# A change to a kernel

A Trainium2 kernel in Tile for eight cores. Each change is traced through the code before it is run; then its result is given, and at the end why.

## The inputs

From the reference program:

~~~python
kernel_name = 'mk_cond_seq_d2_seqx_r4_787b85'
~~~

The reference program's inputs, by name, type and shape, before any split over the cores:

~~~text
x: bfloat16 [2, 1024, 288]
cond_1152: bfloat16 [2, 288]
L0_cond_W_qkv: bfloat16 [288, 864]
L0_cond_b_qkv: bfloat16 [864]
L0_cond_W_proj: bfloat16 [288, 288]
L0_cond_b_proj: bfloat16 [288]
L0_cond_W_fc1: bfloat16 [288, 1152]
L0_cond_b_fc1: bfloat16 [1152]
L0_cond_W_fc2: bfloat16 [1152, 288]
L0_cond_b_fc2: bfloat16 [288]
L0_cond_W_ada: bfloat16 [288, 1728]
L0_cond_b_ada: bfloat16 [1728]
L1_cond_w_adaln: bfloat16 [288, 1728]
L1_cond_b_adaln: bfloat16 [1728]
L1_cond_w_qkv: bfloat16 [288, 864]
L1_cond_b_qkv: bfloat16 [864]
L1_cond_w_proj: bfloat16 [288, 288]
L1_cond_b_proj: bfloat16 [288]
L1_cond_w_gate: bfloat16 [288, 4]
L1_cond_w1: bfloat16 [4, 288, 1152]
L1_cond_b1: bfloat16 [4, 1152]
L1_cond_w2: bfloat16 [4, 1152, 288]
L1_cond_b2: bfloat16 [4, 288]
~~~

## The kernel

This version passes the check below.

~~~python
import concourse.bass as bass
import concourse.tile as tile
from concourse import mybir
from concourse.libnrt import PhysicalAddress, logical_to_physical_core_id
from concourse.masks import make_identity
F32 = mybir.dt.float32
F16 = mybir.dt.float16
BF16 = mybir.dt.bfloat16
ACTF = mybir.ActivationFunctionType
OP = mybir.AluOpType
AX = mybir.AxisListType
PSUM = bass.MemoryType.PSUM
SHIFT = 30.0
DEN_MIN, DEN_MAX = 1e-28, 1e30
QS = 18 ** -0.5
KV_V = 512
KV_W = 512 + 304
GELU = ACTF.Gelu_apprx_tanh
GELU_C = 0.7978845608028654
def input_shard_spec():
    return {"x": ("core_a", ("core_b", "hbm"), None), "cond_1152": ("core_a", None)}
def chip_peers(arm):
    node = arm.node_id_4
    base = arm.logical % 128 - arm.logical % 8
    addr = [PhysicalAddress.from_phys(logical_to_physical_core_id(base + r, node, trn_type="TRN2"))
            for r in range(8)]
    return arm.logical % 8, addr
def kk(k):
    return 97 if k == 2 else 96
def kernel(tc, ins, outs):
    nc = tc.nc
    with tc.tile_pool(name="w", bufs=1) as W, tc.tile_pool(name="act", bufs=1) as A, \
            tc.tile_pool(name="tmp", bufs=3) as T, \
            tc.tile_pool(name="ps_s", bufs=2, space=PSUM) as PS, \
            tc.tile_pool(name="ps_o", bufs=1, space=PSUM) as PO, \
            tc.tile_pool(name="ps_m", bufs=2, space=PSUM) as PM:
        with tc.manual_schedule(engines={mybir.EngineType.PE, mybir.EngineType.Activation, mybir.EngineType.DVE,
                                        mybir.EngineType.Pool}):
            Kernel(tc, nc, ins, outs[0], W, A, T, PS, PO, PM).run()
class Kernel:
    def __init__(self, tc, nc, ins, out, W, A, T, PS, PO, PM):
        self.tc, self.nc, self.ins, self.out = tc, nc, ins, out
        self.W, self.A, self.T, self.PS, self.PO, self.PM = W, A, T, PS, PO, PM
        self.gate_dep = None
        self.last_gelu = None
    def mps(self, dt=F32, n=512):
        return self.PM.tile([128, n], dt, name="ps_m", tag="m")
    def order(self, later, earlier, sync=False):
        self.tc.add_manual_dep(
            later.ins, earlier.ins.name,
            mybir.DependencyInfo(mybir.DependencyClass.Sync if sync else mybir.DependencyClass.NoSync,
                                 mybir.DependencyReason.DATA), reason="order")
    def dma(self, eng, out, in_):
        d = eng.dma_start(out=out, in_=in_)
        if self.gate_dep is not None:
            self.order(d, self.gate_dep, sync=True)
        return d
    def load_aug(self, eng, name, w, b, n, tag=None):
        t = self.W.tile([97, 3, n], BF16, name=name, tag=tag or name)
        self.dma(eng, t[0:96, :, :], w.rearrange("(k p) n -> p k n", p=96))
        self.dma(eng, t[96:97, 2, :], b)
        return t
    def load_qkv(self, l, w, b, engs):
        wr = w.rearrange("(k p) n -> p k n", p=96)
        with self.nc.allow_non_contiguous_dma(reason="16 short runs per bias row"):
            for i in range(2):
                self.dma(engs[1], self.wqk[l][96:97, 2, i, :, :].rearrange("p q (h d) -> p (q h) d", d=32)[:, :, 0:18],
                         b[None, 288 * i:288 * (i + 1)].rearrange("o (h d) -> o h d", d=18))
        self.dma(engs[0], self.qkv_w[l][0:96, :, 0:576], wr[:, :, 0:576])
        self.dma(engs[0], self.qkv_w[l][0:96, :, 576:864], wr[:, :, 576:864])
        self.dma(engs[1], self.qkv_w[l][96:97, 2, 576:864], b[None, 576:864])
    def clear_qk(self, l, eng):
        w = self.wqk[l]
        eng.memset(w[96:97, 2], 0.0)
        for i, v in enumerate((-SHIFT / QS, 1.0)):
            eng.memset(w[96:97, 2, i, :, :].rearrange("p q (h d) -> p (q h) d", d=32)[:, :, 18:19], v)
        eng.memset(w[0:96], 0.0)
    def pad_qk(self, l, engs, parts=(0, 1)):
        w, src = self.wqk[l], self.qkv_w[l]
        for n, (i, q) in enumerate((i, q) for i in parts for q in range(4)):
            engs[n % len(engs)].tensor_copy(
                w[0:96, :, i, q, :].rearrange("p k (h d) -> p k h d", d=32)[:, :, :, 0:18],
                src[0:96, :, i * 288 + q * 72:i * 288 + (q + 1) * 72].rearrange("p k (h d) -> p k h d", d=18))
    def act_set_exp(self):
        p = self.nc.scalar.preload_act_table_set("exp_and_others")
        if self.last_gelu is not None:
            self.order(p, self.last_gelu)
    def ln_stats(self, src):
        nc, T = self.nc, self.T
        st = T.tile([128, 6], F32, name="st", tag="st")
        mv = T.tile([128, 2], F32, name="mv", tag="mv")
        rs = T.tile([128, 1], F32, name="rs", tag="rs")
        nc.vector.bn_stats(st[:], src)
        nc.vector.bn_aggr(mv[:], st[:])
        nc.vector.tensor_scalar(rs[:], mv[:, 1:2], 1e-6, None, OP.add)
        nc.gpsimd.tensor_tensor(rs[:], rs[:], self.mhalf[:], OP.pow)
        return mv, rs
    def ln_stats2(self, x):
        nc, T = self.nc, self.T
        st = T.tile([128, 2, 6], F32, name="st2", tag="st2", bufs=1)
        mv = T.tile([128, 2, 2], F32, name="mv2", tag="mv2", bufs=1)
        rs = T.tile([128, 2], F32, name="rs2", tag="rs2", bufs=1)
        for t in range(2):
            nc.vector.bn_stats(st[:, t, :], x[:, t, :])
        for t in range(2):
            nc.vector.bn_aggr(mv[:, t, :], st[:, t, :])
        nc.vector.tensor_scalar(rs[:], mv[:, :, 1], 1e-6, None, OP.add)
        nc.gpsimd.tensor_tensor(rs[:], rs[:], self.mhalf[:].to_broadcast([128, 2]), OP.pow)
        return [(mv[:, t, :], rs[:, t:t + 1]) for t in range(2)]
    def ln_apply(self, src, xh, mr):
        return self.nc.vector.tensor_scalar(xh, src, mr[0][:, 0:1], mr[1][:], OP.subtract, OP.mult)
    def transposes(self, xh):
        ps = self.PM.tile([96, 3, 128], F16, name="ps_t", tag="m")
        for c in range(3):
            self.nc.tensor.transpose(ps[:, c, :], xh[:, c * 96:(c + 1) * 96], self.ident[:])
        return ps
    def modulate(self, ps, hT, ss, o, act_help):
        nc = self.nc
        for c in range(3):
            if act_help:
                nc.scalar.activation(hT[0:96, c, :], ps[:, c, :], ACTF.Identity,
                                     bias=ss[:, o + c:o + c + 1], scale=ss[:, o + 3 + c:o + 4 + c])
            else:
                nc.vector.tensor_scalar(hT[0:96, c, :], ps[:, c, :],
                                        ss[:, o + 3 + c:o + 4 + c], ss[:, o + c:o + c + 1], OP.mult, OP.add)
    def warm(self, n, pool=None, tag=None):
        ps = pool.tile([128, 512], F32, name="warm", tag=tag) if pool else self.mps()
        for _ in range(n):
            self.nc.tensor.matmul(ps[:], lhsT=self.zero[:, 0:128], rhs=self.zero[:], start=True, stop=True)
    def new_hT(self, name):
        t = self.A.tile([97, 3, 128], F16, name=name)
        self.nc.gpsimd.memset(t[96:97, 2, :], 1.0)
        return t
    def ada_cols(self, l, o, first=False):
        nc = self.nc
        w = self.ada_w[l]
        ss = self.ss[l]
        ps = self.PS.tile([128, 1024], F32, name="s_ps", tag="s") if first else self.mps()
        for jj in range(2):
            j = jj + o // 2
            for c in range(3):
                for k in range(3):
                    nc.tensor.matmul(ps[:, jj * 3 + c:jj * 3 + c + 1],
                                     lhsT=w[0:kk(k), k, j * 288 + c * 96:j * 288 + c * 96 + 128],
                                     rhs=self.sc[0:kk(k), k:k + 1], start=(k == 0), stop=(k == 2))
        nc.vector.tensor_copy(ss[:, o:o + 3], ps[0:96, 0:3])
        nc.vector.tensor_scalar(ss[:, o + 3:o + 6], ps[0:96, 3:6], 1.0, None, OP.add)
    def ada_gate(self, l, j, dt=F32):
        nc = self.nc
        ps = self.PS.tile([128, 512], F32, name="s_ps", tag="s") if (l, j) == (1, 5) else self.mps()
        for k in range(3):
            nc.tensor.matmul(ps[:, 0:288], lhsT=self.scb[0:kk(k), k, :],
                             rhs=self.ada_w[l][0:kk(k), k, j * 288:(j + 1) * 288], start=(k == 0), stop=(k == 2))
        gt = self.W.tile([128, 288], dt, name="g%d_%d" % (l, j), tag="g%d%d" % (l, j))
        nc.vector.tensor_copy(gt[:], ps[:, 0:288])
        return gt
    def k_proj(self, l, t, hT, engs, pool=None, tag=None):
        nc = self.nc
        for p, e in enumerate(engs):
            n = 4 // len(engs)
            ps = pool.tile([128, 512], F32, name="k_ps", tag=tag) if pool else self.mps()
            for k in range(3):
                for i in range(n):
                    nc.tensor.matmul(ps[:, i * 128:(i + 1) * 128], lhsT=self.wqk[l][0:kk(k), k, 1, n * p + i, :],
                                     rhs=hT[0:kk(k), k, :], start=(k == 0 and i == 0), stop=(k == 2),
                                     skip_group_check=True)
            dst = self.kv[l][t][0][:, p * n * 128:(p + 1) * n * 128]
            if e is nc.scalar:
                nc.scalar.copy(dst, ps[:, 0:128 * n])
            else:
                nc.vector.tensor_copy(dst, ps[:, 0:128 * n])
    def v_proj(self, l, t, hT):
        nc = self.nc
        ps = self.mps()
        for k in range(3):
            nc.tensor.matmul(ps[:, 0:288], lhsT=hT[0:kk(k), k, :], rhs=self.qkv_w[l][0:kk(k), k, 576:864],
                             start=(k == 0), stop=(k == 2))
        nc.vector.tensor_copy(self.kv[l][t][0][:, KV_V:].rearrange("p (h d) -> p h d", d=19)[:, :, 0:18],
                              ps[:, 0:288].rearrange("p (h d) -> p h d", d=18))
    def q_proj(self, l, t, hT, act, wide=False, parts=(0, 1)):
        nc = self.nc
        for p in parts:
            ps = self.PS.tile([128, 1024], F32, name="q_ps", tag="s") if wide else self.mps()
            for k in range(3):
                for i in range(2):
                    nc.tensor.matmul(ps[:, i * 128:(i + 1) * 128], lhsT=self.wqk[l][0:kk(k), k, 0, 2 * p + i, :],
                                     rhs=hT[0:kk(k), k, :], start=(k == 0 and i == 0), stop=(k == 2),
                                     skip_group_check=True)
            for j in range(4):
                r = slice(32 * j, 32 * j + 32)
                dst, src = self.qm[t][r, j, 2 * p:2 * p + 2, :], ps[r, 0:256].rearrange("p (q n) -> p q n", n=128)
                if p in act:
                    nc.scalar.copy(dst, src)
                else:
                    nc.vector.tensor_copy(dst, src)
    def exchange(self, l, ts):
        tc = self.tc
        recv = [self.kv[l][t][j] for j in range(1, 4) for t in ts]
        with tc.collective(replica_groups=[list(range(8))], shared_outs=[t[:] for t in recv], sems=4) as cc:
            passed = cc.remote_sem_update_broadcast(cc.sems[3]).ins
            for arm in tc.SwitchCoreId([mybir.EngineType.Pool], n=512):
                r, addr = chip_peers(arm)
                for j in range(1, 4):
                    pa = addr[r - r % 4 + (r - j) % 4]
                    for t in ts:
                        cc.remote_dma(self.kv[l][t][j][:], self.kv[l][t][0][:], remote_sem=cc.sems[j - 1],
                                      pid=pa.pnc, routing_id=pa.rid, dma_engine_mask=0xffff)
            for j in range(1, 4):
                cc.wait_inc(cc.sems[j - 1], 16 * len(ts), acquire=[self.kv[l][t][j][:] for t in ts])
            cc.wait_inc(cc.sems[3], passed.remote_sem_inc(), acquire=[self.kv[l][ts[-1]][3][:]])
    def S(self, u):
        nc = self.nc
        l, qt, halves = self.units[u]
        sp = self.PS.tile([128, 2, 512], F32, name="s_ps", tag="s")
        for i, (q, (j, kt)) in enumerate(halves):
            nc.tensor.matmul(sp[:, i, :], lhsT=self.kv[l][kt][j][:, q * 128:(q + 1) * 128],
                             rhs=self.qm[qt][:, :, q, :], start=True, stop=True)
        pt = self.T.tile([128, 2, 512], BF16, name="pt", tag="pt", bufs=3)
        nc.scalar.activation(pt[:], sp[:], ACTF.Exp, scale=QS)
        self.pts[u] = pt
    def PV(self, u):
        nc = self.nc
        l, qt, halves = self.units[u]
        pt = self.pts.pop(u)
        n = self.seen.get((l, qt), 0)
        if n == 0:
            self.o_ps[l, qt] = self.PO.tile([128, 512], F32, name="o_ps%d" % qt, tag="o%d" % qt)
        o = self.o_ps[l, qt]
        last = None
        for i, (q, (j, kt)) in enumerate(halves):
            for jh in range(4):
                h = 4 * q + jh
                last = nc.tensor.matmul(
                    o[:, h * 19:(h + 1) * 19], lhsT=pt[:, i, jh * 128:(jh + 1) * 128],
                    rhs=self.kv[l][kt][j][:, KV_V + h * 19:KV_V + (h + 1) * 19],
                    start=(n == 0 and jh == 0 and i == 0), stop=(n == 15), skip_group_check=True)
        self.seen[l, qt] = n + 1
        return last
    def range_check(self, l, t):
        nc, T = self.nc, self.T
        den = self.o_ps[l, t][:, 0:304].rearrange("p (h d) -> p h d", d=19)[:, :, 18]
        low = T.tile([128, 16], F32, name="low", tag="low", bufs=2)
        good = T.tile([128, 16], F32, name="good", tag="good", bufs=2)
        cnt = T.tile([128, 1], F16, name="cntg", tag="cntg", bufs=2)
        nc.vector.tensor_scalar(low[:], den, DEN_MIN, None, OP.is_ge)
        nc.vector.scalar_tensor_tensor(good[:], den, DEN_MAX, low[:], OP.is_le, OP.mult)
        with nc.allow_low_precision(reason="a count of at most 16 is exact in fp16"):
            nc.vector.tensor_reduce(cnt[:], good[:], AX.X, OP.add)
        return cnt
    def range_flag(self, cnt):
        nc = self.nc
        ps = self.mps()
        nc.tensor.matmul(ps[:, 0:1], lhsT=self.ones[:], rhs=cnt[:], start=True, stop=True)
        flag = self.T.tile([1, 1], mybir.dt.int32, name="flag", tag="flag", bufs=2)
        nc.vector.tensor_scalar(flag[:], ps[0:1, 0:1], 2047.5, None, OP.is_lt)
        return flag
    def true_max_attention(self, l, t):
        tc, nc, T = self.tc, self.nc, self.T
        o = self.o_ps[l, t]
        sp = self.PS.tile([128, 8, 128], F32, name="s_ps", tag="s")
        pT = self.PM.tile([128, 1024], BF16, name="ps_t", tag="m")
        buf = T.tile([128, 36 * 128], BF16, name="hmall", tag="hmall", bufs=2)
        mx = T.tile([128, 2], F32, name="mx", tag="mx", bufs=1)
        pf, pf2 = buf[:, 0:1024], buf[:, 1024:2048]
        qmf = self.qm[t][:].rearrange("p j q n -> p (j q n)")
        pe, dve, act = self.sems[l, t]
        with tc.tile_critical(name="true_max_%d_%d" % (l, t), sync_engine=mybir.EngineType.PE, no_gpsimd_drain=True):
            E = mybir.EngineType
            engs = [E.PE, E.DVE, E.Activation]
            nc.tensor.matmul(o[:, 0:304], lhsT=self.zero[:, 0:128], rhs=self.zero[:, 0:304],
                             start=True, stop=True, skip_group_check=True)
            with nc.Fori(0, 4, engines=engs) as q, nc.Fori(0, 4, engines=engs) as jh:
                n = q * 4 + jh
                nc.tensor.wait_ge(act, n)
                for i in range(8):
                    mm = nc.tensor.matmul(sp[:, i, :], lhsT=qmf[:, bass.ds((jh * 4 + q) * 128, 128)],
                                          rhs=self.kv[l][i % 2][i // 2][:, bass.ds(q * 128, 128)],
                                          start=(i % 4 == 0), stop=True, skip_group_check=True)
                mm.then_inc(pe, 1)
                nc.vector.wait_ge(pe, n * 3 + 1)
                nc.vector.tensor_reduce(mx[:, 0:1], sp[:], AX.XY, OP.max).then_inc(dve, 1)
                nc.vector.wait_ge(dve, n * 3 + 1)
                nc.vector.tensor_scalar(mx[:, 1:2], mx[:, 0:1], -QS, None, OP.mult).then_inc(dve, 1)
                nc.scalar.wait_ge(dve, n * 3 + 2)
                nc.scalar.activation(pf, sp[:].rearrange("p i n -> p (i n)"), ACTF.Exp, bias=mx[:, 1:2],
                                     scale=QS).then_inc(act, 1)
                nc.tensor.wait_ge(act, n + 1)
                for i in range(8):
                    mm = nc.tensor.transpose(pT[:, i * 128:(i + 1) * 128], pf[:, i * 128:(i + 1) * 128],
                                             self.ident_b[:])
                mm.then_inc(pe, 1)
                nc.vector.wait_ge(pe, n * 3 + 2)
                nc.vector.tensor_copy(pf2, pT[:]).then_inc(dve, 1)
                nc.tensor.wait_ge(dve, n * 3 + 3)
                for i in range(8):
                    mm = nc.tensor.matmul(o[:, bass.ds(n * 19, 19)], lhsT=pf2[:, i * 128:(i + 1) * 128],
                                          rhs=self.kv[l][i % 2][i // 2][:, bass.ds(n * 19 + KV_V, 19)],
                                          start=False, stop=(i == 7), skip_group_check=True)
                mm.then_inc(pe, 1)
    def attn_out(self, l, t, xres, xo, wp):
        nc = self.nc
        osb = self.T.tile([128, 288], F16, name="osb", tag="osb", bufs=2)
        rec = self.T.tile([128, 16], F32, name="rec", tag="rec")
        oT = self.oT[l][t]
        def normalize():
            ov = self.o_ps[l, t][:, 0:304].rearrange("p (h d) -> p h d", d=19)
            nc.vector.reciprocal(rec[:], ov[:, :, 18])
            nc.vector.tensor_tensor(osb[:].rearrange("p (h d) -> p h d", d=18), ov[:, :, 0:18],
                                    rec[:, :, None].to_broadcast([128, 16, 18]), OP.mult)
        def o_transpose():
            nc.vector.tensor_copy(oT[0:96, :, :], self.transposes(osb))
        def project():
            ps = self.mps()
            for k in range(3):
                nc.tensor.matmul(ps[:, 0:288], lhsT=oT[0:kk(k), k, :], rhs=wp()[0:kk(k), k, :],
                                 start=(k == 0), stop=(k == 2))
            nc.vector.tensor_tensor(xo[:], ps[:, 0:288], xres, OP.add)
        normalize()
        cnt = self.range_check(l, t)
        yield "norm", 1
        o_transpose()
        flag = self.range_flag(cnt)
        yield "oT", 1
        project()
        if l == 0:
            yield "project", 0
        E = mybir.EngineType
        bad = nc.values_load(flag[:], engines=[E.PE, E.Activation, E.DVE])
        with self.tc.If(bad > 0):
            self.true_max_attention(l, t)
            normalize()
            o_transpose()
            project()
    def norm_T(self, src, hT, ss, o, gap, label, act_help=False, gap0=0):
        xh = self.T.tile([128, 288], F16, name="xh", tag="xh", bufs=2)
        mr = self.ln_stats(src)
        yield label, gap0
        self.ln_apply(src, xh[:], mr)
        yield label + "A", gap
        self.modulate(self.transposes(xh[:]), hT, ss, o, act_help)
        yield label + "T", 1
    def fc1_group(self, ps, w1, chunks, hT):
        nc = self.nc
        for k in range(3):
            for i, c in enumerate(chunks):
                nc.tensor.matmul(ps[:, i * 128:(i + 1) * 128], lhsT=w1[0:kk(k), k, c * 128:(c + 1) * 128],
                                 rhs=hT[0:kk(k), k, :], start=(k == 0 and i % 4 == 0), stop=(k == 2),
                                 skip_group_check=True)
    def fc2(self, w2, b2, hm, ps):
        nc = self.nc
        nc.tensor.matmul(ps[:, 0:288], lhsT=self.ones[:], rhs=b2[:], start=True, stop=False)
        for c in range(9):
            nc.tensor.matmul(ps[:, 0:288], lhsT=hm[:, c, :], rhs=w2[:, c, :], start=False, stop=(c == 8))
    def chain0(self, t):
        nc, A, T = self.nc, self.A, self.T
        x2 = A.tile([128, 288], F32, name="x2_%d" % t)
        yield from self.attn_out(0, t, self.xt[:, t, :], x2, lambda: self.G["wp0"])
        h2T = self.new_hT("h2T0_%d" % t)
        yield from self.norm_T(x2[:], h2T, self.ss[0], 6, 1, "proj")
        full = T.tile([128, 36, 128], F16, name="hmall", tag="hmall", bufs=2)
        hm = full[:, 0:9, :]
        if t == 0:
            v = full[:, 9:27, :].rearrange("p c n -> p (c n)").bitcast(F32).rearrange("p (c n) -> p c n", n=128)
            th = full[:, 27:36, :]
            for g in range(3):
                r = slice(3 * g, 3 * g + 3)
                ps = self.mps()
                self.fc1_group(ps, self.fc1, range(3 * g, 3 * g + 3), h2T)
                nc.vector.tensor_scalar(hm[:, r, :], ps[:, 0:384].rearrange("p (c n) -> p c n", n=128), 0.5, None,
                                        OP.mult)
                nc.vector.scalar_tensor_tensor(v[:, r, :], hm[:, r, :], 4 * 0.044715, hm[:, r, :], OP.mult, OP.mult)
                nc.vector.scalar_tensor_tensor(v[:, r, :], v[:, r, :], 1.0, hm[:, r, :], OP.add, OP.mult)
                yield "fc1%d" % g, 1
            for g in range(3):
                r = slice(3 * g, 3 * g + 3)
                nc.scalar.activation(th[:, r, :], v[:, r, :], ACTF.Tanh, scale=2 * GELU_C)
                yield "tanh%d" % g, 1
                nc.vector.scalar_tensor_tensor(hm[:, r, :], th[:, r, :], 1.0, hm[:, r, :], OP.add, OP.mult)
        else:
            for g in range(3):
                ps = self.mps()
                self.fc1_group(ps, self.fc1, range(3 * g, 3 * g + 3), h2T)
                self.last_gelu = nc.scalar.activation(hm[:, 3 * g:3 * g + 3, :],
                                                      ps[:, 0:384].rearrange("p (c n) -> p c n", n=128), GELU)
            self.act_set_exp()
        yield "gelu", 1
        ps = self.mps()
        self.fc2(self.w2g, self.b2g, hm, ps)
        x3 = A.tile([128, 288], F32, name="x3_%d" % t)
        nc.vector.tensor_tensor(x3[:], ps[:, 0:288], x2[:], OP.add)
        self.x3[t] = x3
        hT = self.new_hT("hT1_%d" % t)
        yield from self.norm_T(x3[:], hT, self.ss[1], 0, 1, "fc2")
        self.k_proj(1, t, hT, [nc.vector, nc.scalar])
        yield "k", 1
        for step in "vq" if t else "qv":
            if step == "v":
                self.v_proj(1, t, hT)
                self.exchange(1, [t])
            else:
                self.q_proj(1, t, hT, (1,) if t else (0, 1), t == 0)
            yield step, 1
    def gating(self, hT):
        nc, T = self.nc, self.T
        lg = T.tile([128, 4], F32, name="lg", tag="lg")
        ps = self.mps()
        for k in range(3):
            nc.tensor.matmul(ps[:, 0:4], lhsT=hT[0:96, k, :], rhs=self.L1["gate"][:, k, :],
                             start=(k == 0), stop=(k == 2))
        nc.vector.tensor_copy(lg[:], ps[:, 0:4])
        cnt = T.tile([128, 4], F32, name="cnt", tag="cnt")
        cmp = T.tile([128, 4, 4], F32, name="cmp", tag="cmp")
        for j in range(4):
            lj = lg[:, j:j + 1]
            if j > 0:
                nc.vector.tensor_tensor(cmp[:, j, 0:j], lj.to_broadcast([128, j]), lg[:, 0:j], OP.is_gt)
            nc.vector.tensor_tensor(cmp[:, j, j:4], lj.to_broadcast([128, 4 - j]), lg[:, j:4], OP.is_ge)
        nc.vector.tensor_reduce(cnt[:], cmp[:].rearrange("p j e -> p e j"), AX.X, OP.add)
        sel = T.tile([128, 4], F32, name="sel", tag="sel")
        nc.vector.tensor_scalar(sel[:], cnt[:], 2.5, None, OP.is_lt)
        sl = T.tile([128, 4], F32, name="sl", tag="sl")
        nc.vector.tensor_tensor(sl[:], sel[:], lg[:], OP.mult)
        sm = T.tile([128, 1], F32, name="sm", tag="sm")
        nc.vector.tensor_reduce(sm[:], sl[:], AX.X, OP.add)
        d = T.tile([128, 4], F32, name="d", tag="d")
        nc.vector.tensor_scalar(d[:], lg[:], 2.0, sm[:], OP.mult, OP.subtract)
        nc.scalar.activation(d[:], d[:], ACTF.Tanh, scale=0.5)
        nc.vector.tensor_scalar(d[:], d[:], 0.5, 0.5, OP.mult, OP.add)
        cw = T.tile([128, 4], F32, name="cw", tag="cw")
        nc.vector.tensor_tensor(cw[:], d[:], sel[:], OP.mult)
        return cw
    def chain1(self, t, tail):
        nc, A, T, L1 = self.nc, self.A, self.T, self.L1
        x4 = A.tile([128, 288], F32, name="x4_%d" % t)
        yield from self.attn_out(1, t, self.x3[t][:], x4, lambda: self.G["wp1"])
        h2T = self.new_hT("h2T1_%d" % t)
        yield from self.norm_T(x4[:], h2T, self.ss[1], 6, 1 if tail else 2, "proj",
                               gap0=1 if tail else 0)
        hm = T.tile([128, 36, 128], F16, name="hmall", tag="hmall", bufs=2)
        acc = A.tile([128, 288], F32, name="acc%d" % t)
        def out_expert(e):
            pieces = [(0, 288)] if e < 3 else cuts
            for i, (a, b) in enumerate(pieces):
                ps = self.mps()
                for c in range(9):
                    nc.tensor.matmul(ps[:, 0:b - a], lhsT=hm[:, 9 * e + c, :], rhs=L1["w2"][e][:, c, a:b],
                                     start=(c == 0), stop=(c == 8))
                dst = acc[:] if e < 3 else fin[i][:]
                nc.vector.scalar_tensor_tensor(dst, ps[:, 0:b - a], cw[:, e:e + 1], acc[:, a:b], OP.mult, OP.add)
                if e == 3:
                    gather(i, a, b)
        def gather(i, a, b):
            n = b - a
            fall = A.tile([128, 8, n], BF16, name="fall%d%d" % (t, i))
            with self.tc.collective(replica_groups=[list(range(8))], shared_outs=[fall[:]], sems=1) as cc:
                inc = cc.remote_dma_broadcast_einops(fall[:], fin[i][:], remote_sem=cc.sems[0],
                                                     repeat="R p f -> S p R f")
                cc.wait_inc(cc.sems[0], inc, acquire=[fall[:]])
            of = self.out.rearrange("b (r t p) c -> p (b r) t c", t=2, p=128)
            nc.sync.dma_start(out=of[:, :, t, a:b], in_=fall[:])
        def bias2():
            ps = self.PM.tile([128, 128], F16, name="ps_t", tag="m")
            nc.tensor.transpose(ps[:], cwp[:], self.ident[:])
            cwT = T.tile([128, 128], F16, name="cwT", tag="cwT", bufs=1)
            nc.vector.tensor_copy(cwT[:], ps[:])
            return cwT
        def bias2_add(cwT):
            ps = self.mps()
            nc.tensor.matmul(ps[:, 0:288], lhsT=cwT[:], rhs=self.G["b2g"][:], start=True, stop=True)
            nc.vector.tensor_tensor(acc[:], ps[:, 0:288], x4[:], OP.add)
        def group(ps, c0, c1):
            for i, c in enumerate(range(c0, c1)):
                for k in range(3):
                    nc.tensor.matmul(ps[:, i * 128:(i + 1) * 128],
                                     lhsT=L1["w1"][c // 9][0:kk(k), k, (c % 9) * 128:(c % 9 + 1) * 128],
                                     rhs=h2T[0:kk(k), k, :], start=(k == 0 and i % 4 == 0), stop=(k == 2),
                                     skip_group_check=True)
        def gelu(c0, c1, src):
            self.last_gelu = nc.scalar.activation(hm[:, c0:c1, :], src, GELU)
        cw = self.gating(h2T)
        cwp = self.cwp[t]
        nc.vector.tensor_copy(cwp[:, 0:4], cw[:])
        cuts = [(0, 288)]
        fin = [A.tile([128, b - a], BF16, name="fin%d%d" % (t, i)) for i, (a, b) in enumerate(cuts)]
        yield 1
        c = 0
        while c < 36 and not self.attn_done:
            ps = self.mps()
            group(ps, c, c + 4)
            nc.vector.tensor_copy(hm[:, c:c + 4, :], ps[:].rearrange("p (c n) -> p c n", n=128))
            c += 4
            yield 2
        done = 0
        if c:
            gelu(0, c, hm[:, 0:c, :])
        cwT = None
        while done < 4:
            if c < 36:
                n = min(8, 36 - c)
                ps = self.PS.tile([128, 1024], F32, name="s_ps", tag="s")
                group(ps, c, c + n)
                gelu(c, c + n, ps[:, 0:128 * n].rearrange("p (c n) -> p c n", n=128))
                c += n
                if cwT is None:
                    cwT = bias2()
                yield 1
            if 9 * (done + 1) <= c - 8 or c == 36:
                if done == 0:
                    bias2_add(cwT)
                out_expert(done)
                done += 1
                yield 1
    def b2_rows(self, name):
        t = self.W.tile([128, 288], BF16, name=name)
        self.nc.gpsimd.memset(t[:], 0.0)
        return t
    def run(self):
        tc, nc, ins, W, A, T = self.tc, self.nc, self.ins, self.W, self.A, self.T
        p0, p1 = "L0_cond_", "L1_cond_"
        c_col = W.tile([96, 3], BF16, name="c_col")
        xt = self.xt = A.tile([128, 2, 288], BF16, name="xt")
        ada0 = W.tile([97, 3, 1728], BF16, name="ada0", tag="ada")
        self.ada_w = [ada0]
        self.qkv_w = [W.tile([97, 3, 864], BF16, name="qkv%d" % l) for l in range(2)]
        self.wqk = [W.tile([97, 3, 2, 4, 128], BF16, name="wqk%d" % l) for l in range(2)]
        self.ss = [W.tile([96, 12], F32, name="ss%d" % l) for l in range(2)]
        self.zero = W.tile([128, 512], F16, name="zero")
        self.mhalf = W.tile([128, 1], F32, name="mhalf")
        self.sc = W.tile([97, 3], F16, name="sc")
        self.qm = [A.tile([128, 4, 4, 128], F16, name="qm%d" % t) for t in range(2)]
        self.ident = W.tile([128, 128], F16, name="ident")
        wa = ins[p0 + "W_ada"].rearrange("(k p) n -> p k n", p=96)
        nc.sync.dma_start(out=xt[:], in_=ins["x"][0].rearrange("(t p) c -> p t c", p=128))
        with nc.allow_non_contiguous_dma(reason="tiny"):
            nc.gpsimd.dma_start(out=c_col[:], in_=ins["cond_1152"][0].rearrange("(k p) -> p k", p=96))
        nc.scalar.dma_start(out=ada0[0:96, :, 0:608], in_=wa[:, :, 0:608])
        nc.sync.dma_start(out=ada0[96:97, 2, :], in_=ins[p0 + "b_ada"][None, :])
        self.act_set_exp()
        nc.vector.memset(self.zero[:], 0.0)
        self.clear_qk(0, nc.vector)
        nc.vector.memset(self.mhalf[:], -0.5)
        nc.vector.memset(self.sc[:], 1.0)
        make_identity(nc, self.ident[:])
        self.ident_b = W.tile([128, 128], BF16, name="ident_b")
        self.load_qkv(0, ins[p0 + "W_qkv"], ins[p0 + "b_qkv"], [nc.scalar, nc.sync])
        self.warm(10)
        nc.gpsimd.memset(self.qm[0][:], 0.0)
        hT = [self.new_hT("hT0_%d" % t) for t in range(2)]
        xh = [T.tile([128, 288], F16, name="xh", tag="xh", bufs=2) for t in range(2)]
        ex = W.tile([96, 3], F32, name="ex")
        nc.scalar.activation(ex[:], c_col[:], ACTF.Exp, scale=-1.0)
        mr = self.ln_stats2(xt)
        nc.vector.tensor_scalar(ex[:], ex[:], 1.0, None, OP.add)
        nc.vector.reciprocal(ex[:], ex[:])
        nc.vector.tensor_tensor(self.sc[0:96, :], ex[:], c_col[:], OP.mult)
        for t in range(2):
            self.gate_dep = self.ln_apply(xt[:, t, :], xh[t][:], mr[t])
        self.dma(nc.sync, ada0[0:96, :, 608:1728], wa[:, :, 608:1728])
        self.pad_qk(0, [nc.gpsimd], (0,))
        self.ada_cols(0, 0, True)
        pt0 = [self.transposes(xh[t][:]) for t in range(2)]
        for t in range(2):
            self.modulate(pt0[t], hT[t], self.ss[0], 0, t == 1)
        self.pad_qk(0, [nc.vector], (1,))
        nc.gpsimd.memset(self.qm[1][:], 0.0)
        self.cwp = [A.tile([128, 128], F16, name="cwp%d" % t) for t in range(2)]
        for t in range(2):
            nc.gpsimd.memset(self.cwp[t][:], 0.0)
        self.scb = W.tile([97, 3, 128], F16, name="scb")
        nc.gpsimd.tensor_copy(self.scb[:], self.sc[:, :, None].to_broadcast([97, 3, 128]))
        self.kv = [[[A.tile([128, KV_W], F16, name="kv%d_%d_%d" % (l, t, j)) for j in range(4)]
                    for t in range(2)] for l in range(2)]
        for l in range(2):
            for t in range(2):
                nc.gpsimd.memset(self.kv[l][t][0][:, KV_V:], 1.0)
        self.oT = [[A.tile([97, 3, 128], F16, name="oT%d_%d" % (l, t)) for t in range(2)] for l in range(2)]
        self.ones = W.tile([128, 128], F16, name="ones")
        def load_proj(eng, l, w, b):
            t = W.tile([97, 3, 288], BF16, name="proj%d" % l, tag="proj")
            self.dma(eng, t[0:96], w.rearrange("(k p) n -> p k n", p=96))
            self.dma(eng, t[96:97, 2, :], b)
            return t
        proj = [load_proj(nc.sync, 0, ins[p0 + "W_proj"], ins[p0 + "b_proj"][None, :])]
        fc2 = W.tile([128, 9, 288], BF16, name="fc2")
        self.dma(nc.sync, fc2[:], ins[p0 + "W_fc2"].rearrange("(k p) n -> p k n", p=128))
        b2_0 = self.b2_rows("b2_0")
        self.dma(nc.sync, b2_0[0:1, :], ins[p0 + "b_fc2"][None, :])
        L1 = self.L1 = {}
        G = self.G = {}
        self.x3 = [None, None]
        self.w2g = W.tile([128, 9, 288], F16, name="w2g")
        self.b2g = W.tile([128, 288], F16, name="b2g")
        def fold_gate(l, g):
            wp = W.tile([97, 3, 288], F16, name="wp%d" % l)
            for k in range(3):
                n = kk(k)
                nc.gpsimd.tensor_tensor(wp[0:n, k, :], proj[l][0:n, k, :], g[0:n, :], OP.mult)
            return wp
        def hook_load(last):
            self.gate_dep = last
            self.fc1 = self.load_aug(nc.sync, "fc1", ins[p0 + "W_fc1"], ins[p0 + "b_fc1"][None, :], 1152)
            w = W.tile([97, 3, 1728], BF16, name="ada1", tag="ada")
            self.dma(nc.sync, w[0:96], ins[p1 + "w_adaln"].rearrange("(k p) n -> p k n", p=96))
            self.dma(nc.sync, w[96:97, 2, :], ins[p1 + "b_adaln"][None, :])
            self.ada_w.append(w)
            self.clear_qk(1, nc.gpsimd)
            self.load_qkv(1, ins[p1 + "w_qkv"], ins[p1 + "b_qkv"], [nc.sync, nc.sync])
            proj.append(load_proj(nc.sync, 1, ins[p1 + "w_proj"], ins[p1 + "b_proj"][None, :]))
            L1["gate"] = W.tile([96, 3, 4], BF16, name="wgate")
            self.dma(nc.sync, L1["gate"][:], ins[p1 + "w_gate"].rearrange("(k p) n -> p k n", p=96))
            L1["w1"], L1["w2"] = [], []
            self.b2r = self.b2_rows("b2_1")
            self.dma(nc.sync, self.b2r[0:4, :], ins[p1 + "b2"][:, :])
            for e in range(4):
                L1["w1"].append(self.load_aug(nc.sync, "w1_%d" % e, ins[p1 + "w1"][e], ins[p1 + "b1"][e:e + 1], 1152))
                t = W.tile([128, 9, 288], BF16, name="w2_%d" % e)
                self.dma(nc.sync, t[:], ins[p1 + "w2"][e].rearrange("(k p) n -> p k n", p=128))
                L1["w2"].append(t)
        def gate_msa0(last):
            G["wp0"] = fold_gate(0, self.ada_gate(0, 2))
        def gate_mlp0(last):
            g = self.ada_gate(0, 5)
            nc.gpsimd.tensor_tensor(self.b2g[:], b2_0[:], g[:], OP.mult)
            for c in range(9):
                nc.gpsimd.tensor_tensor(self.w2g[:, c, :], fc2[:, c, :], g[:], OP.mult)
        def pad1(last):
            self.pad_qk(1, [nc.gpsimd])
        def gate_msa1(last):
            G["wp1"] = fold_gate(1, self.ada_gate(1, 2))
        def gate_mlp1(last):
            g = self.ada_gate(1, 5, F16)
            G["b2g"] = W.tile([128, 288], F16, name="b2g1")
            nc.vector.tensor_tensor(G["b2g"][:], self.b2r[:], g[:], OP.mult)
            G["g1"] = g
        def fold_w2(e, c0, c1):
            w = L1["w2"][e]
            w16 = w[:].bitcast(F16)
            nc.vector.tensor_tensor(w16[:, c0:c1, :], w[:, c0:c1, :],
                                    G["g1"][:, None, :].to_broadcast([128, c1 - c0, 288]), OP.mult)
            if c1 == 9:
                L1["w2"][e] = w16
        U = self.units = []
        quads = range(4)
        def both(l, qt, k0, k1):
            return [(l, qt, [(q, k0), (q, k1)]) for q in quads]
        def single(l, qt, k):
            return [(l, qt, [(q, k), (q + 1, k)]) for q in (0, 2)]
        U += single(0, 0, (0, 0)) + single(0, 0, (0, 1))
        for j in range(1, 4):
            U += both(0, 0, (j, 0), (j, 1))
        for j in range(4):
            U += both(0, 1, (j, 0), (j, 1))
        U += single(1, 0, (0, 0)) + single(1, 0, (1, 0)) + both(1, 0, (2, 0), (3, 0)) + single(1, 0, (0, 1))
        U += single(1, 1, (0, 0)) + single(1, 0, (1, 1)) + both(1, 0, (2, 1), (3, 1))
        U += single(1, 1, (1, 0)) + both(1, 1, (2, 0), (3, 0)) + both(1, 1, (0, 1), (1, 1)) + both(1, 1, (2, 1), (3, 1))
        self.sems = {(l, t): [tc.alloc_semaphore("true_max_%s_%d_%d" % (n, l, t)) for n in ("pe", "dve", "act")]
                     for l in range(2) for t in range(2)}
        self.pts, self.seen, self.o_ps = {}, {}, {}
        self.attn_done = False
        N = len(U)
        hooks = {1: lambda last: self.ada_cols(0, 6), 2: gate_msa0, 3: gate_mlp0, 4: hook_load,
                 8: lambda last: self.q_proj(0, 1, hT[1], (), parts=(0,)),
                 10: lambda last: self.q_proj(0, 1, hT[1], (), parts=(1,)), 21: pad1, 13: lambda last: self.ada_cols(1, 0),
                 }
        for e in range(4):
            hooks[41 + 2 * e] = lambda last, e=e: fold_w2(e, 0, 5)
            hooks[42 + 2 * e] = lambda last, e=e: fold_w2(e, 5, 9)
        c00, c01 = self.chain0(0), self.chain0(1)
        c10, c11 = self.chain1(0, False), self.chain1(1, True)
        steps = {
            15: [(c00, "norm")], 16: [(c00, "oT")], 17: [(c00, "proj"), (c00, "projA")], 19: [(c00, "projT")],
            20: [(c00, "fc10")], 21: [(c00, "fc11")], 22: [(c00, "fc12"), (c00, "tanh0")], 23: [(c00, "tanh1")],
            24: [(c00, "tanh2")], 25: [(c00, "gelu"), (c00, "fc2"), (c00, "fc2A")], 28: [(c00, "fc2T")],
            30: [(c00, "k")],
            31: [(c01, "norm"), (c00, "q"), (c01, "oT"), (c01, "project"), ("S", 0), (c01, "proj"), (c00, "v"),
                 (c01, "projA")],
            32: [("gelu_set", 0), (gate_msa1, 0), (c01, "projT"), (gate_mlp1, 0)], 33: [(c01, "gelu"), (c01, "fc2"), ("S", 0), (c01, "fc2A")],
            35: [(c01, "fc2T")], 36: [(c01, "k"), (c01, "v")], 37: [(c01, "q")], 45: [(lambda last: self.ada_cols(1, 6), 0)]}
        plan = [[c10, 49, 1]]
        need = {32: 31, 33: 31, 34: 33, 35: 33, 40: 37, 41: 37}
        def gap_of(d):
            return None if d is None else d[1] if isinstance(d, tuple) else d
        def advance(chain, label):
            while next(chain)[0] != label:
                pass
        self.q_proj(0, 0, hT[0], (1,), True)
        self.k_proj(0, 0, hT[0], [nc.vector, nc.scalar])
        self.k_proj(0, 1, hT[1], [nc.vector], self.PO, "o1")
        self.S(0)
        self.S(1)
        self.v_proj(0, 0, hT[0])
        self.v_proj(0, 1, hT[1])
        self.exchange(0, [0, 1])
        for l in range(2):
            for t in range(2):
                nc.gpsimd.memset(self.oT[l][t][:], 1.0)
        nc.gpsimd.memset(self.ones[:], 1.0)
        nc.gpsimd.tensor_copy(self.ident_b[:], self.ident[:])
        ahead = 2
        for u in range(N):
            while ahead < min(N, u + 3) and need.get(ahead, -1) < u:
                self.S(ahead)
                ahead += 1
            last = self.PV(u)
            if u in hooks:
                hooks[u](last)
            for chain, label in steps.get(u, ()):
                if chain is None:
                    self.warm(label, self.PO, "o0")
                elif chain == "gelu_set":
                    nc.scalar.preload_act_table_set("gelu_apprx_tanh_and_others")
                elif chain == "W":
                    self.warm(label)
                elif chain == "WS":
                    self.warm(label, self.PS, "s")
                elif chain == "S":
                    self.S(ahead)
                    ahead += 1
                elif callable(chain):
                    chain(last)
                else:
                    advance(chain, label)
            for st in plan:
                if st[1] <= u < N - 1:
                    for _ in range(st[2]):
                        st[1] = u
                        d = gap_of(next(st[0], None))
                        if d is None:
                            st[1] = N
                            break
                        if d > 1:
                            st[1] = u + d
                            break
            while ahead < min(N, u + 3) and need.get(ahead, u + 1) <= u:
                self.S(ahead)
                ahead += 1
        self.attn_done = True
        rest = [c11, c10]
        while rest:
            d = gap_of(next(rest[0], None))
            if d is None:
                rest.pop(0)
            elif len(rest) > 1:
                for _ in range(d):
                    if next(rest[1], None) is None:
                        rest.pop(1)
                        break
~~~

## The check

Each version is built for the chip and then run in the instruction-level simulator with its race detector on. The run must end, and the outputs must be finite and agree with the reference within bounds. A version can fail by a data race, a semaphore race, a deadlock, NaN or inf, wrong values, a read of memory that it has not written, or a refusal by the build. The simulator fills memory that was never written with NaN and refuses most reads of bytes that still belong to an earlier tile. Tile gives a tile its slot at its first write; tiles of one tag take their slots in the order in which the code first writes them, while other ready work may be reordered; a deadlock over slots is found when the kernel is built.

## Change 1, to the kernel above

~~~diff
--- before.py
+++ after.py
@@ -658,7 +658,7 @@
         self.pts, self.seen, self.o_ps = {}, {}, {}
         self.attn_done = False
         N = len(U)
-        hooks = {1: lambda last: self.ada_cols(0, 6), 2: gate_msa0, 3: gate_mlp0, 4: hook_load,
+        hooks = {14: lambda last: self.ada_cols(0, 6), 2: gate_msa0, 4: gate_mlp0, 5: hook_load,
                  8: lambda last: self.q_proj(0, 1, hT[1], (), parts=(0,)),
                  10: lambda last: self.q_proj(0, 1, hT[1], (), parts=(1,)), 21: pad1, 13: lambda last: self.ada_cols(1, 0),
                  }
~~~

### Trace

1. The diff has one hunk, in the `hooks` dictionary.
 - `ada_cols(0, 6)` goes from key 1 to key 14. It reads `ada_w[0]` (tile `ada0`, pool W, tag "ada"), writes a PSUM tile of tag "m", and writes `ss[0][:, 6:12]`.
 - `gate_mlp0` goes from key 3 to key 4. It reads `ada0` columns 1440:1728, writes a tag "m" tile and gate tile `g0_5`, then `b2g` and `w2g`.
 - `hook_load` goes from key 4 to key 5. It sets `gate_dep` to the last PV matmul of u=5 and starts the layer 1 loads, `ada1` (tag "ada") included.
 - Keys 8, 10, 13 and 21 are untouched, and no key is duplicated; 41 to 48 are added later.

2. `gate_mlp0` at u=4. Is its result still in time? The readers of `w2g` and `b2g` are `self.fc2(self.w2g, self.b2g, hm, ps)` in `chain0`, first reached when "fc2" is advanced at u=25. `g = self.ada_gate(0, 5)` reads `ada0` before `hook_load` at u=5. This closes.

3. `hook_load` at u=5. The first printed users of its products are `ada_cols(1, 0)` at u=13, `fc1` under the "fc10" advance at u=20, and `pad1` at u=21. All follow u=5 in code order. `self.ada_w.append(w)` runs at u=5, so index 1 exists at u=13. The Python names resolve.

4. `ada_cols(0, 6)` at u=14. Is `ss[0][:, 6:12]` written before its reader? The reader is `modulate` in `norm_T(x2[:], h2T, self.ss[0], 6, ...)`, reached by (c00, "projT") at u=19. For t=1 it is reached at u=32. The writes at u=14 come first, so this dependence closes. The columns read are j=2+o//2: with o=6, j is 3 and 4, columns 864 up to 4*288+192+128=1472, inside 1728.

5. The same call also reads `ada0`, now after another tile has taken tag "ada" in the code. Pool W has `bufs=1`: `ada0 = W.tile([97, 3, 1728], BF16, name="ada0", tag="ada")` and `w = W.tile([97, 3, 1728], BF16, name="ada1", tag="ada")` share one slot. Who uses that slot, in code order?
 - before the loop: `ada_cols(0, 0, True)` reads `ada0`.
 - u=2: `gate_msa0` reads `ada0`; u=4: `gate_mlp0` reads `ada0`.
 - u=5: the DMA into `w[0:96]` is the first write of `ada1`, which needs the slot.
 - u=13: `ada_cols(1, 0)` reads `ada1`.
 - u=14: `ada_cols(0, 6)` reads `ada0`.
 Before the change the last reader of `ada0` was u=3, ahead of the write at u=4. Now a reader stands after it.

6. Could the late read simply see `ada1`'s bytes? A tile's release depends on all of its accessors, so `ada0` is released only after the 18 matmuls of u=14. The `ada1` DMA therefore waits for those matmuls, and stale data does not arise unless the slot were given early, which the release rule excludes.

7. Can the u=14 matmuls run without `ada1`? The u=13 call has `lhsT=w[0:kk(k), k, ...]` with `w = self.ada_w[1]`, on PE, so it waits for the `ada1` DMA. PE is listed in `tc.manual_schedule(engines={mybir.EngineType.PE, ...})`, which keeps u=13's matmuls ahead of u=14's if it means code order; that builder body is not printed. Does the outcome rest on it?

8. It does not. Both calls take `self.mps()`, tag "m" of `PM`. Tiles of one tag are first written in code order. The u=13 tile's first write is the matmul with jj=0, c=0, k=0, which reads `ada1`. The u=14 tile's first write must come after it. The cycle is: `ada1` DMA waits for the release of `ada0`; the release waits for u=14's matmuls; their first PSUM write waits for u=13's first matmul; that matmul waits for the `ada1` DMA. Two PSUM buffers do not help, since the order and not the count binds.

9. The sync queue adds nothing that breaks the cycle: the loads may be reordered, but `ada1` itself cannot start. Only an extra "ada" slot would free it, and `tc.tile_pool(name="w", bufs=1)` gives one, with no `bufs` on either tile.

10. Remaining places: `gate_msa1` (u=32) and `ada_cols(1, 6)` (u=45) read `ada1` later and sit behind the same cycle. No new operand, shape or engine appears, and no SBUF tile is added, so no legality or space question arises.

11. The forecast is a deadlock over the single "ada" slot, certain on any schedule that respects the first-write order of tag "m", and met when the kernel is built, ahead of any race or numerical comparison. Steps 2 to 4 show no other fault.

Verdict before the run: it deadlocks (chance of passing: 3 in 100).

### Result

The version deadlocked.

~~~text
concourse.bass_interp.DeadlockException: Deadlock detected!
Tile ada1_3538 (needed by I-3539, InstDMACopy from kernel.py::54) is waiting for a slot of tag 'ada' of pool 'w' (bufs=1); all of that tag's slots are held by ada0_116.
If the tiles on a line above must be live at the same time, raise bufs= for their tag or give some of them another tag.
Core 0, ins I-3705, InstMatmult from kernel.py::143 deadlocked waiting for instruction I-3539, InstDMACopy from kernel.py::54 to complete in instruction I-3705
Core 0, ins I-3706, InstMatmult from kernel.py::143 deadlocked waiting for instruction I-3539, InstDMACopy from kernel.py::54 to complete in instruction I-3706
Core 0, ins I-3706, InstMatmult from kernel.py::143 deadlocked waiting for instruction I-3705, InstMatmult from kernel.py::143 to start in instruction I-3706
Core 0, ins I-3707, InstMatmult from kernel.py::143 deadlocked waiting for instruction I-3706, InstMatmult from kernel.py::143 to start in instruction I-3707
Core 0, ins I-3709, InstMatmult from kernel.py::143 deadlocked waiting for instruction I-3707, InstMatmult from /opt
~~~

## Trying a fix

Steps 5 and 8 found it: `ada1_3538`, needed by DMA I-3539, waits for tag 'ada' (bufs=1), held by `ada0_116`; matmul I-3705 waits for I-3539. Key 14 is the fault. The `ada0` read must precede key 5; free key 3 still delays it without another slot.

~~~diff
--- before.py
+++ after.py
@@ -659,5 +659,5 @@
         self.attn_done = False
         N = len(U)
-        hooks = {14: lambda last: self.ada_cols(0, 6), 2: gate_msa0, 4: gate_mlp0, 5: hook_load,
+        hooks = {3: lambda last: self.ada_cols(0, 6), 2: gate_msa0, 4: gate_mlp0, 5: hook_load,
                  8: lambda last: self.q_proj(0, 1, hT[1], (), parts=(0,)),
                  10: lambda last: self.q_proj(0, 1, hT[1], (), parts=(1,)), 21: pad1, 13: lambda last: self.ada_cols(1, 0),
~~~

All readers of `ada0` now stand at u=2, 3 and 4, ahead of the first write of `ada1` at u=5, so the slot can be released. The gates keep their new keys and `ada_cols(0, 6)` stays later than its original u=1. No tile, tag or byte is added. `ada_cols(1, 0)` at u=13 and `modulate` at u=19 still follow their producers. The remaining risk is a hidden ordering fault from the shifted loads, which looks small. Chance of passing: 95 in 100.

The patched version passed the check.

The run confirms that moving `ada_cols(0, 6)` ahead of `hook_load` cures the deadlock for the check; the patched version was not run on a chip. It gives up most of that hook's delay, u=3 instead of u=14, and keeps the other two moves. The forecast's "All readers of `ada0` now stand at u=2, 3 and 4" leaves out `ada_cols(0, 0, True)` before the loop. Its "The gates keep their new keys" fits only `gate_mlp0`: `gate_msa0` was at key 2 throughout, and the other hook with a new key is `hook_load`. The sentence "The `ada0` read must precede key 5" is stricter than the cycle asks: it is enough that the read stands before the first reader of `ada1` at key 13, so a key such as 12 would not close this cycle; that was not run. A separate tag for `ada1`, untested, would cost 10368 more bytes per partition, more than the SBUF pools leave free.

## Why change 1 failed

A tile is released only after all its accessors, and a tile that shares its single slot is placed at its own first write. The rule comes from Tile's releases and from `bufs=1` on pool W. Before the change every loop reader of `ada0`, at keys 1, 2 and 3, stood ahead of the load at key 4, so the release never depended on work behind that load. After it, the release waits for the matmuls of key 14, which on PE stand behind those of key 13, and these wait for the load of `ada1`, which waits for the release.

On a chip. The build stops while the instructions are being ordered, so no program exists and nothing reaches a chip.

The trace in hindsight. Steps 5 to 8 decided it, and they hold.

One sentence of step 9 goes too far: "Only an extra "ada" slot would free it" leaves out another way: another order of the readers. The patched version keeps `bufs=1` and frees the slot by having the last `ada0` reader at key 4, before the load at key 5.

Step 7 left open how strictly `manual_schedule` holds PE to code order. The message shows start-order waits between successive matmuls of the chain it prints. Step 8's tag "m" ordering is a second support that the printed lines do not show.

Step 4 misquotes the index: "j=2+o//2" would give 5 for o=6, whereas the code has `j = jj + o // 2`, which gives the 3 and 4 that the step then uses. Step 10 leaves out `gate_mlp1`, which also reads `ada1` at u=32; this does not touch the verdict.

To carry over. When a hook that reads a tile is moved past the load that reuses its single-slot tag, list all readers of both tiles in code order: on an engine kept in order, no reader of the old tile may stand after a reader of the new one.
